# A change to a kernel

A Trainium2 kernel in raw Bass. Each change is traced through the code before it is run; then its result is given, and at the end why.

## The inputs

From the reference program:

~~~python
kernel_name = 'mk_sandwich_d1_jaxref_r8_4f4f7a'
_drawn_inputs = setup_inputs
def setup_inputs(seed: int=0):
    np.random.seed(seed)
    _w = jnp.asarray
    def _L0_attn_setup():
        import jax, jax.numpy as jnp
        import numpy as np
        B, S, D = (4, 128, 128)
        H, M = (16, 64)
        HD = D // H
        key = jax.random.key(seed)
        ks = jax.random.split(key, 8)
        return {'query': jax.random.normal(ks[0], (B, S, D), dtype=jnp.float32), 'w_qkv': jax.random.normal(ks[1], (3 * D, D), dtype=jnp.float32) * D ** (-0.5), 'b_qkv': jax.random.normal(ks[2], (3 * D,), dtype=jnp.float32) * 0.02, 'w_out': jax.random.normal(ks[3], (D, D), dtype=jnp.float32) * D ** (-0.5), 'b_out': jax.random.normal(ks[4], (D,), dtype=jnp.float32) * 0.02, 'freq_q': jax.random.normal(ks[5], (H, M, HD), dtype=jnp.float32), 'freq_k': jax.random.normal(ks[6], (H, M, HD), dtype=jnp.float32), 'freq_v': jax.random.normal(ks[7], (H, M, HD), dtype=jnp.float32)}
    _L0_attn_in = _L0_attn_setup()
    def _L0_ffn_setup():
        import jax, jax.numpy as jnp
        import numpy as np
        B, S, H, F, E, K = (2, 128, 128, 256, 8, 2)
        key = jax.random.key(seed)
        ks = jax.random.split(key, 5)
        scale_h = 1.0 / np.sqrt(H)
        scale_f = 1.0 / np.sqrt(F)
        return {'inputs': jax.random.normal(ks[0], (B, S, H), dtype=jnp.float32), 'router_w': jax.random.normal(ks[1], (H, E), dtype=jnp.float32) * scale_h, 'w1': jax.random.normal(ks[2], (E, H, F), dtype=jnp.float32) * scale_h, 'w3': jax.random.normal(ks[3], (E, H, F), dtype=jnp.float32) * scale_h, 'w2': jax.random.normal(ks[4], (E, F, H), dtype=jnp.float32) * scale_f}
    _L0_ffn_in = _L0_ffn_setup()
    _d = {'L0_attn_query': _L0_attn_in['query'], 'L0_attn_w_qkv': _L0_attn_in['w_qkv'], 'L0_attn_b_qkv': _L0_attn_in['b_qkv'], 'L0_attn_w_out': _L0_attn_in['w_out'], 'L0_attn_b_out': _L0_attn_in['b_out'], 'L0_attn_freq_q': _L0_attn_in['freq_q'], 'L0_attn_freq_k': _L0_attn_in['freq_k'], 'L0_attn_freq_v': _L0_attn_in['freq_v'], 'L0_ffn_router_w': _L0_ffn_in['router_w'], 'L0_ffn_w1': _L0_ffn_in['w1'], 'L0_ffn_w3': _L0_ffn_in['w3'], 'L0_ffn_w2': _L0_ffn_in['w2']}
    _x0 = _d['L0_attn_query']
    _d['L0_attn_query'] = jax.random.normal(jax.random.fold_in(jax.random.key(seed), 1), (8, 512, 128), dtype=_x0.dtype)
    del _x0
    return _d
def setup_inputs(seed=0):
    import zlib
    import numpy as np
    out = dict(_drawn_inputs(seed))
    spreads = {}
    factors = {'L0_attn_b_out': 3.857}
    for name, (base, spread) in spreads.items():
        noise = np.random.default_rng([zlib.crc32(name.encode()), seed]).standard_normal(out[name].shape)
        drawn = base * np.exp(spread * noise) if base else spread * noise
        out[name] = jnp.asarray(drawn.astype(out[name].dtype))
    for name, factor in factors.items():
        out[name] = (out[name] * factor).astype(out[name].dtype)
    return out
~~~

## The kernel

This version passes the check below. Parts that the changes do not touch are left out, as marked.

~~~python
from contextlib import ExitStack
import numpy as np
import concourse.bass as bass
from concourse import mybir
ALU = mybir.AluOpType
ACT = mybir.ActivationFunctionType
AX = mybir.AxisListType
F32 = mybir.dt.float32
F32R = mybir.dt.float32r
BF16 = mybir.dt.bfloat16
I32 = mybir.dt.int32
P = 128
B, S, D = 8, 512, 128
H, M, HD = 16, 64, 8
E, F = 8, 256
FC = F // P
EPS = 1e-5
CUT = float(S - M)
TS = S // P
SEQS = 2
NG = B // SEQS
TG = TS * SEQS
NT = NG * TG
STEP = 8
HALF = STEP // 2
AHEAD = 3
BATCHES = ((0, 1), (1, 3), (3, 4))
NB = len(BATCHES)
BT = [(end - first) * TG for first, end in BATCHES]
BTURNS = [-(-(2 * n + E - 1) // STEP) for n in BT]
FIRST = [sum(BTURNS[:r]) for r in range(NB)]
TURNS = sum(BTURNS)
MOST = max(BT)
ET = max(BTURNS) * STEP
RING = 2 * TG
ZT = 4
ZTURNS = BTURNS[0] + 1, BTURNS[0] + 1 + BT[0] // ZT
NTURNS = ZTURNS[1] + 1, ZTURNS[1] + 1 + BT[0] // ZT
LATE = FIRST[2] + 1
PARTS = ((TG, 3 * TG), (3 * TG, NT - 2), (NT - 2, NT))
OUTS = tuple((k, k + ZT) for k in range(0, NT - ZT, ZT)) + ((NT - ZT, NT - 2), (NT - 2, NT))
WAIT_START, WAIT_RED, WAIT_ATTENTION, WAIT_OF, WAIT_Z, WAIT_COUNTS = 100, 16, 36, 20, 16, 34
WAIT_LAST, WAIT_FIRST, WAIT_LOW = 16, 8, 10
BIG = 3.0e38
assert STEP % 2 == 0 and NTURNS[1] <= LATE <= TURNS - 1
def at_least(eng, sem, n):
    if isinstance(n, int) and n <= 0:
        return
    eng.wait_ge(sem, n)
def parts(widths):
    at, n = {}, 0
    for name, w in widths:
        at[name] = slice(n, n + w)
        n += w
    return at, n
FRONT, N_FRONT = parts([("ftab", TS * P), ("wqkv", 3 * D), ("ident", P), ("fq", D), ("fk", D), ("fv", D)])
BACK, N_BACK = parts([("ginv", S), ("wout", D), ("rw", E), ("tri", P), ("down", E), ("keep_small", E * TG), ("keep", E * MOST),
                      ("tile", ET * (E - 1))])
BIAS, N_BIAS = parts([("bqkv", 3 * D), ("bout", D)])
def build(nc, x_in, front_in, back_in, bias_in, w13_in, w2_in, out):
    with ExitStack() as ctx:
        ctx.enter_context(nc.allow_low_precision(reason="sums of small whole numbers, kept as integers"))
        def sb(name, shape, dt=F32):
            return ctx.enter_context(nc.sbuf_tensor(name, shape, dt))
        def bank(name):
            return ctx.enter_context(nc.psum_tensor(name, [P, 512], F32))
        def sem(name):
            return ctx.enter_context(nc.semaphore(name))
# ... lines 69 to 80 left out
        j_row = back[:, BACK["tile"]]
        bias = sb("bias", [1, N_BIAS])
        bout = bias[:, BIAS["bout"]]
        bqkv = sb("bqkv", [1, 3 * D])
        tri = sb("tri", [P, P], BF16)
        ones = sb("ones", [P, P], BF16)
        fold = sb("fold", [P, M])
        eps = sb("eps", [P, 1])
        fqk = sb("fqk", [P, D])
        w13 = sb("w13", [P, E * 2 * F])
# ... lines 91 to 111 left out
        NH = SEQS * H
# ... lines 113 to 127 left out
        sq2 = sb("sq2", [P, TG])
        var2 = sb("var2", [P, TG])
        sd2 = sb("sd2", [P, TG])
        r2 = sb("r2", [P, TG])
        st3 = sb("st3", [P, TG, 6])
# ... lines 133 to 171 left out
        before = sb("before", [1, ET * 7])
# ... lines 173 to 197 left out
        pair = [ctx.enter_context(nc.psum_tensor(f"pair{i}", [P, 2, 512], F32)) for i in range(4)]
# ... lines 199 to 202 left out
        xg, yg = ([nc.dram_tensor(f"{name}{r}", [BTURNS[r] * STEP * P, D], F32, kind="Internal").ap()
# ... lines 204 to 247 left out
        s_sq2 = sem("difference_squared2")
        s_var2 = sem("variance2")
        s_sd2 = sem("deviation2")
        s_r2 = sem("reciprocal2")
        s_x1 = sem("x1_ready")
# ... lines 253 to 262 left out
        s_xn2p = sem("xn2_turned")
        s_xn2t = sem("xn2t_copied")
        s_lg = sem("logits_done")
        s_top = sem("top2_steps")
        s_cnt = sem("counts_ready")
        s_last = sem("last_batch_copied")
        s_pfx = sem("prefix_done")
        s_rt = sem("route_steps")
        s_slots = sem("slots_ready")
        s_cols = sem("columns_ready")
        s_scat = [sem(f"rows_scattered_{r}") for r in range(NB)]
        s_gap = sem("gaps_ready")
        s_e2 = sem("gap_exp")
        s_wt = sem("weights_of_pairs")
        s_xeA = sem("rows_loaded_a")
        s_xeB = sem("rows_loaded_b")
        s_xt = sem("tile_turned")
        s_xh = sem("tile_high")
        s_xl = sem("tile_low")
        s_gu = sem("gate_up_done")
        s_silu = sem("silu_done")
        s_h = sem("hidden_ready")
        s_ht = sem("hidden_turned")
        s_hc = sem("hidden_copied")
        s_dn = sem("down_done")
        s_ye = sem("tile_out")
        s_stA = sem("tiles_stored_a")
        s_stB = sem("tiles_stored_b")
        s_gat = [sem("pair_gathered_even"), sem("pair_gathered_odd")]
        s_za = sem("first_weighted")
        s_z = sem("sum_ready")
        s_stz = sem("stats_z")
        s_halfz = sem("halves_joined_z")
        s_sqz = sem("difference_squared_z")
        s_sumz = sem("variance_summed_z")
        s_var = sem("variance_z")
        s_rz = sem("rsqrt_z")
        s_rz2 = sem("deviation_z_inverted")
        s_sdz = sem("deviation_z")
        s_cz = sem("shift_z")
        s_zn = sem("z_scaled")
        s_out = sem("out_ready")
        s_stored = sem("out_stored")
        x_dram = x_in.rearrange("(g t p) d -> g p t d", p=P, t=TG)
        out_dram = out.rearrange("(t p) d -> p t d", p=P)
        N_EXP = 2
        TOP, RT = 11, 11
        EARLY, PREFIX, ROUTED = 3, 9, 11
        block = ctx.enter_context(nc.Block())
        @block.sync
        def _(sp):
            for g in range(NG):
                at_least(sp, s_x, 16 * g)
                sp.dma_start(x[:, g * TG:(g + 1) * TG, :], x_dram[g]).then_inc(s_x, 16)
            sp.dma_start(w13[:], w13_in).then_inc(s_we, 16)
            sp.dma_start(w2[:].rearrange("p (e n) -> p e n", n=2 * F)[:, :, 0:FC * D],
                         w2_in.rearrange("p (e n) -> p e n", n=FC * D)).then_inc(s_we, 16)
            sp.wait_ge(s_zero, 1)
            for r in range(NB):
                for turn in range(BTURNS[r]):
                    part = xg[r][turn * STEP * P:(turn + 1) * STEP * P, :]
                    sp.dma_start(part.rearrange("(p j) d -> p (j d)", p=P), zero[:]).then_inc(s_xgz, 16)
            def batch_of(turn):
                return max(r for r in range(NB) if FIRST[r] <= turn)
            def tiles_of(dram, turn, half):
                r = batch_of(turn)
                at = ((turn - FIRST[r]) * STEP + half * HALF) * P
                return dram[r][at:at + HALF * P, :].rearrange("(j p) d -> p j d", p=P)
            def load(turn, half):
                if turn in FIRST:
                    r = batch_of(turn)
                    sp.wait_ge(s_scat[r], 16 * 2 * BT[r])
                at_least(sp, s_xt, STEP * (turn - 1) + HALF * (half + 1))
                sp.dma_start(xe[:, half * HALF:(half + 1) * HALF, :], tiles_of(xg, turn, half)).then_inc(
                    (s_xeA, s_xeB)[half], 16)
            def store(turn, half):
                sp.wait_ge(s_ye, STEP * turn + HALF * (half + 1))
                sp.dma_start(tiles_of(yg, turn, half), ye[:, half * HALF:(half + 1) * HALF, :]).then_inc(
                    (s_stA, s_stB)[half], 16)
            def store_out(k):
                first, end = OUTS[k]
                sp.wait_ge(s_out, end)
                sp.dma_start(out_dram[:, first:end, :], x[:, first:end, :]).then_inc(s_stored, 16)
            stored = 0
            load(0, 0)
            load(0, 1)
            for turn in range(TURNS):
                if turn < TURNS - 1:
                    load(turn + 1, 0)
                if turn:
                    store(turn - 1, 1)
                if turn < TURNS - 1:
                    load(turn + 1, 1)
                store(turn, 0)
                if turn > NTURNS[0] and stored < BT[0] // ZT:
# ... lines 358 to 365 left out
        def _(pool):
# ... lines 367 to 372 left out
            def scatter(r, t):
                k = BATCHES[r][0] * TG + t
                for i in range(2):
                    pool.indirect_dma_start(
                        out=xg[r], out_offset=bass.IndirectOffsetOnAxis(ap=slots[:, i, k:k + 1], axis=0),
                        in_=xn2[:, k, :], in_offset=None).then_inc(s_scat[r], 16)
            pool.wait_ge(s_xgz, 16 * TURNS)
            for r in range(NB):
                if r == 1:
                    pool.wait_ge(s_halves, 1)
                    pool.wait_ge(s_var3e, 1)
                    nc.gpsimd.tensor_tensor(r3[:], var3e[:], half[:], ALU.pow).then_inc(s_r3, 1)
                pool.wait_ge(s_slots, 2 * (r + 1))
                pool.wait_ge(s_xn2, BATCHES[r][1] * TG - (TS if r == NB - 1 else 0))
                if r == NB - 1:
                    pool.wait_ge(s_xn2v, TS)
                for t in range(BT[r]):
                    scatter(r, t)
            def gather(k, r):
                at_least(pool, s_z, k - RING + 1)
                at_least(pool, s_gat[k % 2], 32 * (k // 2))
                for i, y_ in enumerate((ya, yb)):
                    pool.indirect_dma_start(
                        out=y_[:, k % RING, :], out_offset=None, in_=yg[r],
                        in_offset=bass.IndirectOffsetOnAxis(ap=slots[:, i, k:k + 1], axis=0),
                    ).then_inc(s_gat[k % 2], 16)
            for r in range(NB):
                pool.wait_ge(s_stA, 16 * (FIRST[r] + BTURNS[r]))
                pool.wait_ge(s_stB, 16 * (FIRST[r] + BTURNS[r]))
                for k in range(BATCHES[r][0] * TG, BATCHES[r][1] * TG):
                    gather(k, r)
                if r == 0:
                    pool.wait_ge(s_var, 1)
                    nc.gpsimd.tensor_tensor(rz[:, 0:BT[0]], var[:, 0:BT[0]], half[:], ALU.pow).then_inc(s_rz, 1)
        @block.scalar
        def _(act):
            act.dma_start(front[:], front_in).then_inc(s_front, 16)
            act.dma_start(bias[:], bias_in).then_inc(s_bias, 16)
            act.dma_start(back[:], back_in).then_inc(s_back, 16)
            act.wait_ge(s_const, 1)
            def deviations1(part, n):
                act.wait_ge(s_var1, n)
                nc.scalar.activation(sd1[:, part], var1[:, part], ACT.Sqrt, bias=eps[:], scale=1.0 / D).then_inc(s_sd1, 1)
            def norm1(f, first, end):
                act.wait_ge(s_nm1, (1, 2, 2, 3)[f])
                for t in range(first, end):
                    n = f * TG + t
                    nc.scalar.activation(xn[:, t, :], x[:, n, :], ACT.Identity, bias=nm1[:, n:n + 1],
                                         scale=r1[:, n:n + 1]).then_inc(s_xn, 1)
            def norm3(b, first, end):
                act.wait_ge(s_nm3, b + 1)
                for t in range(first, end):
                    n = b * TG + t
                    nc.scalar.activation(xn2[:, n, :], x[:, n, :], ACT.Identity, bias=nm3[:, t:t + 1],
                                         scale=r3[:, t:t + 1]).then_inc(s_xn2, 1)
            def step(f, m, b):
                if f is not None:
                    act.wait_ge(s_dft, f + 1)
                    nc.scalar.activation(xft[:], dft_, ACT.Copy).then_inc(s_xft, 1)
                if f == 1:
                    deviations1(slice(3 * TG, NT), 3)
                if b is not None:
                    if b < NG - 1:
                        norm3(b, TS, TG)
                if m is not None:
                    act.wait_ge(s_var2, m + 1)
                    nc.scalar.activation(sd2[:], var2[:], ACT.Sqrt, bias=eps[:], scale=1.0 / D).then_inc(s_sd2, 1)
                if b is not None:
                    for q in range(SEQS):
                        act.wait_ge(s_xn2p, SEQS * b + q + 1)
                        nc.scalar.activation(xn2t[:, q, :], (pb[6 + q] if b == NG - 1 else turned3[q]), ACT.Copy).then_inc(s_xn2t, 1)
                if f is not None and 0 < f < NG - 1:
                    norm1(f + 1, 0, TS)
                if f is not None:
                    act.wait_ge(s_nmx, f + 1)
                    nc.scalar.activation(ex[:], small[0:NH, 0:M], ACT.Exp, bias=nmx[:], accum_out=exs[:]).then_inc(s_ex, 1)
                    nc.scalar.activation(ex0[:], nmx[:], ACT.Exp).then_inc(s_ex, 1)
                if f is not None and f + 1 < NG:
                    norm1(f + 1, TS if f else 0, TG)
                if m is not None and f is None:
                    high(0, 0)
                    high(1, 1)
                    act.wait_ge(s_gap, NG - 1)
                    nc.scalar.activation(e2[:, 0:NT - TG], gap[:, 0:NT - TG], ACT.Exp, scale=-1.0).then_inc(s_e2, 1)
                    silu(0, 0)
                if m is not None and f is not None:
                    act.wait_ge(s_var3, m + 1)
                    nc.scalar.activation(sd3[:], var3[:], ACT.Sqrt, bias=eps[:], scale=1.0 / D).then_inc(s_sd3, 1)
                if f is not None:
                    act.wait_ge(s_oftp, f + 1)
                    nc.scalar.activation(oft[:], of_t[:, 0:SEQS * P], ACT.Copy).then_inc(s_oft, 1)
                if m is not None:
                    norm3(m, 0, TS)
                if f is not None:
                    act.wait_ge(s_zp, f + 1)
                    nc.scalar.activation(zs[:], z_, ACT.Copy).then_inc(s_zs, 1)
            def high(j, k):
                act.wait_ge(s_xt, j + 1)
                nc.scalar.activation(xh[:, k % 2, :], pb[k % 2][:, 0:P], ACT.Copy).then_inc(s_xh, 1)
            def silu(j, k):
                act.wait_ge(s_gu, j + 1)
                nc.scalar.activation(gate[:, k % 2, :], pb[2 + k % 2][:, 0:F], ACT.Silu).then_inc(s_silu, 1)
            deviations1(slice(0, TG), 1)
            norm1(0, 0, TG)
            deviations1(slice(TG, 3 * TG), 2)
            step(0, None, None)
            step(1, 0, None)
            step(2, 1, 0)
            step(3, 2, 1)
            step(None, NG - 1, NG - 2)
            step(None, None, NG - 1)
            def hidden_out(j, k):
                act.wait_ge(s_ht, j + 1)
                nc.scalar.activation(hidt[:, k % 2, :], pb[4 + k % 2][:, 0:F], ACT.Copy).then_inc(s_hc, 1)
            def tile_out(j, k, turn):
                act.wait_ge(s_dn, j + 1)
                if k == 0:
                    at_least(act, s_stA, 16 * turn)
                if k == HALF:
                    at_least(act, s_stB, 16 * turn)
                nc.scalar.activation(ye[:, k, :], pb[6 + k % 2][:, 0:D], ACT.Copy).then_inc(s_ye, 1)
            def tile_step(j, k, turn, last=False):
                if not (last and k + 1 >= STEP):
                    hidden_out(j + 1, k + 1)
                if not (last and k + AHEAD + 1 >= STEP):
                    high(j + AHEAD + 1, k + AHEAD + 1)
                if not (last and k + AHEAD >= STEP):
                    silu(j + AHEAD, k + AHEAD)
                tile_out(j, k, turn)
# ... lines 502 to 506 left out
            for k in range(STEP):
                tile_step(k, k, 0)
            with act.Fori(1, TURNS - 1) as turn:
                for k in range(STEP):
                    tile_step(turn * STEP + k, k, turn)
            for k in range(STEP):
                tile_step((TURNS - 1) * STEP + k, k, TURNS - 1, last=True)
            act.wait_ge(s_gap, NG)
            nc.scalar.activation(e2[:, NT - TG:], gap[:, NT - TG:], ACT.Exp, scale=-1.0).then_inc(s_e2, 1)
            for i, (first, end) in enumerate(PARTS):
                act.wait_ge(s_sumz, i + 2)
                nc.scalar.activation(sdz[:, first:end], varz[:, first:end], ACT.Sqrt, bias=eps[:],
                                     scale=1.0 / D).then_inc(s_sdz, 1)
                act.wait_ge(s_cz, 2 * (i + 2))
                for k in range(first, end):
                    nc.scalar.activation(zn[:, k, :], za[:, k, :], ACT.Identity, bias=shift[:, k:k + 1],
                                         scale=rz[:, k:k + 1]).then_inc(s_zn, 1)
        @block.vector
        def _(dve):
            V = nc.vector
            V.memset(eps[:], EPS).then_inc(s_const, 1)
            V.memset(ones[:], 1.0).then_inc(s_const, 1)
            def wide(v, n):
                return v.unsqueeze(2).broadcast_to([v.shape[0], v.shape[1], n])
            def every(v, n):
                return v.unsqueeze(1).broadcast_to([v.shape[0], n, v.shape[1]])
            def row(buf, k):
                return buf[:, bass.ds(k, 1), :].rearrange("p a d -> p (a d)")
            def hold(sem_, n):
                dve.wait_ge(sem_, n)
                dve.sem_inc(s_held, 1)
            def moments(st, mean, dif, m2, sq, var_, s_half, s_sq, s_var_, n):
                V.tensor_tensor(mean, st[:, :, 1], st[:, :, 4], ALU.add).then_inc(s_half, 1)
                V.tensor_tensor(dif, st[:, :, 1], st[:, :, 4], ALU.subtract).then_inc(s_half, 1)
                V.tensor_tensor(m2, st[:, :, 2], st[:, :, 5], ALU.add).then_inc(s_half, 1)
                dve.wait_ge(s_half, 3 * n)
                V.scalar_tensor_tensor(sq, dif, D / 4.0, dif, ALU.mult, ALU.mult).then_inc(s_sq, 1)
                dve.wait_ge(s_sq, n)
                V.tensor_tensor(var_, sq, m2, ALU.add).then_inc(s_var_, 1)
            def centre1(first, end, n):
                for g in range(first, end):
                    hold(s_x, 16 * (g + 1))
                    for t in range(g * TG, (g + 1) * TG):
                        V.bn_stats(st1[:, t, :], x[:, t, :]).then_inc(s_st1, 1)
                part = slice(first * TG, end * TG)
                dve.wait_ge(s_st1, end * TG)
                moments(st1[:, part, :], mean1[:, part], dif1[:, part], m2_1[:, part], sq1[:, part], var1[:, part],
                        s_half1, s_sq1, s_var1, n)
            def scales1(first, end, n):
                part = slice(first * TG, end * TG)
                dve.wait_ge(s_sd1, n)
                V.reciprocal(r1[:, part], sd1[:, part]).then_inc(s_r1, 1)
                dve.wait_ge(s_r1, n)
                V.scalar_tensor_tensor(nm1[:, part], mean1[:, part], -0.5, r1[:, part], ALU.mult,
                                       ALU.mult).then_inc(s_nm1, 1)
                dve.wait_ge(s_nm1, n)
            def step(f, m, b):
                if m is not None:
                    for t in range(TG):
                        if t % TS == 0:
                            hold(s_y, SEQS * m + t // TS + 1)
                        V.bn_stats(st2[:, t, :], y[:, t // TS, t % TS * P:(t % TS + 1) * P]).then_inc(s_st2, 1)
                    dve.wait_ge(s_st2, TG * (m + 1))
                    moments(st2, mean2[:], dif2[:], m2_2[:], sq2[:], var2[:], s_half2, s_sq2, s_var2, m + 1)
                if f is not None:
                    filtered(f)
                if f == 0:
                    scales1(1, 3, 2)
                if m is not None:
                    dve.wait_ge(s_sd2, m + 1)
                    V.reciprocal(r2[:], sd2[:]).then_inc(s_r2, 1)
                    dve.wait_ge(s_r2, m + 1)
                    V.scalar_tensor_tensor(shift2[:, m * TG:(m + 1) * TG], mean2[:], -0.5, r2[:],
                                           ALU.mult, ALU.mult)
                if f is None:
                    for i in range(2 * TG - TOP + 1):
                        residual_piece(m, i)
                    top2(b)
                for t in range(TG + 1) if f is not None else ():
                    if m is not None:
                        residual(m, t)
                    if f is not None and t == 1:
                        largest(f)
                    if f is not None and t == 2:
                        negated(f)
                    if f == 0 and t == 3:
                        centre1(3, NG, 3)
                    if f is not None and t == 4:
                        total(f)
                    if f is not None and t == 5:
                        inverted(f)
                    if f is not None and t == 6:
                        weighted(f)
                if f == 1:
                    scales1(3, NG, 3)
                if m is not None:
                    dve.wait_ge(s_st3, TG * (m + 1))
                    moments(st3, mean3[:], dif3[:], m2_3[:], sq3[:], var3[:], s_half3, s_sq3, s_var3, m + 1)
                if f is not None:
                    spread(f)
                if m is not None and f is None:
                    dve.wait_ge(s_var3, NG)
                    V.tensor_scalar(var3e[:], var3[:], 1.0 / D, EPS, ALU.mult, ALU.add).then_inc(s_var3e, 1)
                if m is not None and f is not None:
                    inverted3(m)
                    shifts3(m)
                if b is not None and f is not None:
                    top2(b)
                for r in range(NB):
                    if b is not None and b + 1 == BATCHES[r][1]:
                        route(r)
            def x1_of(m, t):
                V.scalar_tensor_tensor(row(x, m * TG + t), y[:, t // TS, t % TS * P:(t % TS + 1) * P],
                                       r2[:, t:t + 1], row(x, m * TG + t), ALU.mult, ALU.add).then_inc(s_x1, 1)
            def x1_moments(m, t):
                hold(s_x1, m * TG + t + 1)
                V.bn_stats(st3[:, t, :], row(x, m * TG + t)).then_inc(s_st3, 1)
            def residual(m, t):
                if t < TG:
                    x1_of(m, t)
                if t > 0:
                    x1_moments(m, t - 1)
            def residual_piece(m, i):
                t = (i + 1) // 2
                if i == 0 or i % 2 == 1 and t < TG:
                    x1_of(m, t)
                else:
                    x1_moments(m, (i - 1) // 2)
            def last_norm3(i):
                if i < 2:
                    low(i, i)
                if i == 4:
                    shifts3(NG - 1)
                if i == RT - 2:
                    piece(0)
                if i == 5:
                    dve.wait_ge(s_nm3, NG)
                if 5 <= i < 5 + TS:
                    t = TS + i - 5
                    n = (NG - 1) * TG + t
                    V.tensor_scalar(xn2[:, n, :], x[:, n, :], r3[:, t:t + 1], nm3[:, t:t + 1], ALU.mult,
                                    ALU.add).then_inc(s_xn2v, 1)
            def inverted3(m):
                dve.wait_ge(s_sd3, m + 1)
                V.reciprocal(r3[:], sd3[:]).then_inc(s_r3, 1)
            def shifts3(m):
                dve.wait_ge(s_r3, m + 1)
                V.scalar_tensor_tensor(nm3[:], mean3[:], -0.5, r3[:], ALU.mult, ALU.mult).then_inc(s_nm3, 1)
            def filtered(f):
                dve.wait_ge(s_qkvp, SEQS * (f + 1))
                V.tensor_tensor(qw[:], qkv[:, :, 0:D], every(fqk[:], SEQS), ALU.mult).then_inc(s_qw, 1)
                V.tensor_tensor(vw[:], qkv[:, :, 2 * D:3 * D], every(fv, SEQS), ALU.mult).then_inc(s_vw, 1)
                dve.wait_ge(s_qw, f + 1)
                V.tensor_tensor(prod[:], qw[:], qkv[:, :, D:2 * D], ALU.mult).then_inc(s_prod, 1)
                dve.wait_ge(s_prod, f + 1)
                V.tensor_reduce(red[:], prod[:].rearrange("p s (h e) -> p (s h) e", e=HD), AX.X,
                                ALU.add).then_inc(s_red, 1)
            def largest(f):
                dve.wait_ge(s_sc, f + 1)
                V.tensor_reduce(mx[:], small[0:NH, 0:M], AX.X, ALU.max).then_inc(s_mx, 1)
            def negated(f):
                dve.wait_ge(s_mx, f + 1)
                V.tensor_scalar(nmx[:], mx[:], 0.0, -1.0, ALU.max, ALU.mult).then_inc(s_nmx, 1)
            def total(f):
                dve.wait_ge(s_ex, 2 * (f + 1))
                V.scalar_tensor_tensor(tot[:], ex0[:], CUT, exs[:], ALU.mult, ALU.add).then_inc(s_tot, 1)
            def inverted(f):
                dve.wait_ge(s_tot, f + 1)
                V.reciprocal(rtot[:], tot[:]).then_inc(s_rtot, 1)
            def weighted(f):
                dve.wait_ge(s_rtot, f + 1)
                V.tensor_scalar(attn[:], every(ex[:], 2), rtot[:, 0:1], None, ALU.mult).then_inc(s_attn, 1)
            def spread(f):
                dve.wait_ge(s_at, f + 1)
                dve.wait_ge(s_vw, f + 1)
                V.tensor_tensor(of[:].rearrange("p s (h e) -> p (s h) e", e=HD),
                                vw[:].rearrange("p s (h e) -> p (s h) e", e=HD),
                                wide(small[:, M:M + NH], HD), ALU.mult).then_inc(s_of, 1)
            def low(j, k):
                dve.wait_ge(s_xh, j + 1)
                V.tensor_tensor(xl[:, k % 2, :], pb[k % 2][:, 0:P], xh[:, k % 2, :].bitcast(F32),
                                ALU.subtract).then_inc(s_xl, 1)
            def hidden(j, k):
                dve.wait_ge(s_silu, j + 1)
                V.tensor_tensor(hid[:, k % 2, :], pb[2 + k % 2][:, F:2 * F], gate[:, k % 2, :],
                                ALU.mult).then_inc(s_h, 1)
            def piece(i):
                if i % 2 == 0:
                    hidden(i // 2, i // 2)
                else:
                    low(i // 2 + 2, i // 2 + 2)
            def place(b):
                return (b - max(first for first, _ in BATCHES if first <= b)) * TG
            def top2(b):
                dve.wait_ge(s_lg, b + 1)
                logits = (last_logits[:] if b == NG - 1 else route_[:, 0:TG * E]).rearrange("p (t e) -> p t e", e=E)
                n = TOP * b
                at = place(b)
                oh1_, oh2_ = oh1[:, at:at + TG, :], oh2[:, at:at + TG, :]
                def then(ins):
                    nonlocal n
                    ins.then_inc(s_top, 1)
                    if b == NG - 2 and n % TOP < TOP - 1:
                        residual_piece(NG - 1, 2 * TG - TOP + 1 + n % TOP)
                    if b == NG - 1 and n % TOP % 2 == 1:
                        piece(EARLY + n % TOP // 2)
                    n = n + 1
                    dve.wait_ge(s_top, n)
                then(V.tensor_reduce(m1[:], logits, AX.X, ALU.max))
                then(V.tensor_tensor(eq[:], logits, wide(m1[:], E), ALU.is_equal))
                then(V.tensor_tensor(eqd[:], eq[:], every(e_down, TG), ALU.mult))
                then(V.tensor_reduce(i1[:], eqd[:], AX.X, ALU.max))
                then(V.tensor_tensor(oh1_, every(e_down, TG), wide(i1[:], E), ALU.is_equal))
                then(V.scalar_tensor_tensor(rest[:], oh1_, -BIG, logits, ALU.mult, ALU.add))
                then(V.tensor_reduce(m2[:], rest[:], AX.X, ALU.max))
                then(V.tensor_tensor(eq[:], rest[:], wide(m2[:], E), ALU.is_equal))
                then(V.tensor_tensor(eqd[:], eq[:], every(e_down, TG), ALU.mult))
                then(V.tensor_reduce(i2[:], eqd[:], AX.X, ALU.max))
                then(V.tensor_tensor(oh2_, every(e_down, TG), wide(i2[:], E), ALU.is_equal))
                V.tensor_tensor(gap[:, bass.ds(b * TG, TG)], m1[:], m2[:], ALU.subtract).then_inc(s_gap, 1)
                for r in range(NB):
                    if b + 1 == BATCHES[r][1]:
                        V.tensor_tensor(cnt[:, 0:E * BT[r]].rearrange("p (e t) -> p t e", t=BT[r]),
                                        oh1[:, 0:BT[r], :], oh2[:, 0:BT[r], :], ALU.add).then_inc(s_cnt, 1)
            def route(r):
                n, nt = RT * r, BT[r]
                first, tiles_of_batch = BATCHES[r][0] * TG, BTURNS[r] * STEP
                def then(ins):
                    nonlocal n
                    ins.then_inc(s_rt, 1)
                    if r == 1:
                        last_norm3(n % RT)
                    if r == NB - 1 and ROUTED + n % RT < 2 * (STEP + AHEAD) - 1:
                        piece(ROUTED + n % RT)
                    n = n + 1
                    dve.wait_ge(s_rt, n)
                def flat(v):
                    return v[:, 0:E * nt]
                def by_expert(v):
                    return flat(v).rearrange("p (e t) -> p e t", t=nt)
                def by_tile(v):
                    return flat(v).rearrange("p (e t) -> p t e", t=nt)
                if r == NB - 1:
                    prefix, totals = last_sums[:, 0, :], last_sums[:, 1, :]
                else:
                    prefix, totals = route_[:, 64:64 + E * nt], route_[:, 64 + E * MOST:64 + E * MOST + E * nt]
                    dve.wait_ge(s_pfx, r + 1)
                then(V.tensor_tensor_scan(flat(inc), t_keep[nt], totals, 0.0, ALU.mult, ALU.add))
                then(V.tensor_scalar(up[:], by_expert(inc)[:, :, nt - 1], float(P - 1), None, ALU.add))
                then(V.tensor_scalar(tiles[:], up[:], 7, None, ALU.arith_shift_right))
                then(V.tensor_tensor_scan(cum[:], ones[:, 0:E], tiles[:], 0.0, ALU.mult, ALU.add))
# ... lines 758 to 778 left out
            dve.wait_ge(s_bias, 16)
            V.tensor_scalar(bqkv[:], bias[:, BIAS["bqkv"]], float(S), None, ALU.mult).then_inc(s_const, 1)
            dve.wait_ge(s_fqk, 1)
            centre1(1, 3, 2)
# ... lines 783 to 788 left out
            def weights(part, n):
                dve.wait_ge(s_e2, n)
                V.tensor_scalar(e2p[:, part], e2[:, part], 1.0, None, ALU.add).then_inc(s_wt, 1)
                dve.wait_ge(s_wt, 3 * n - 2)
                V.reciprocal(wt1[:, part], e2p[:, part]).then_inc(s_wt, 1)
                dve.wait_ge(s_wt, 3 * n - 1)
                V.tensor_tensor(wt2[:, part], wt1[:, part], e2[:, part], ALU.mult).then_inc(s_wt, 1)
                dve.wait_ge(s_wt, 3 * n)
            def first_row(k, odd):
                dve.wait_ge(s_gat[odd], (k >> 1) * 32 + 32)
                V.tensor_scalar(row(za, k), row(ya, wrap(k)), wt1[:, bass.ds(k, 1)], None, ALU.mult).then_inc(s_za, 1)
            def second_row(k):
                dve.wait_ge(s_za, k + 1)
                V.scalar_tensor_tensor(row(za, k), row(yb, wrap(k)), wt2[:, bass.ds(k, 1)], row(za, k),
                                       ALU.mult, ALU.add).then_inc(s_z, 1)
            def sum_moments(k):
                hold(s_z, k + 1)
                V.bn_stats(row(stz, k), row(za, k)).then_inc(s_stz, 1)
            def wrap(k):
                return k & (RING - 1)
            def variances(n, first, end):
                part = slice(first, end)
                dve.wait_ge(s_stz, end)
                moments(stz[:, part, :], meanz[:, part], difz[:, part], m2_z[:, part], sqz[:, part],
                        varz[:, part], s_halfz, s_sqz, s_sumz, n + 1)
            def inverted_deviations(n, first, end):
                part = slice(first, end)
                dve.wait_ge(s_sdz, n)
                V.reciprocal(rz[:, part], sdz[:, part]).then_inc(s_rz2, 1)
                dve.wait_ge(s_rz2, n)
            def shifts(n, first, end):
                part = slice(first, end)
                V.scalar_tensor_tensor(cz[:, part], meanz[:, part], -0.5, rz[:, part], ALU.mult,
                                       ALU.mult).then_inc(s_cz, 1)
                dve.wait_ge(s_cz, 2 * n + 1)
                V.tensor_tensor(shift[:, part], cz[:, part], shift2[:, part], ALU.add).then_inc(s_cz, 1)
            def norm_of(n):
                variances(n, *PARTS[n - 1])
                inverted_deviations(n, *PARTS[n - 1])
                shifts(n, *PARTS[n - 1])
            def added(k):
                dve.wait_ge(s_zn, k + 1)
                V.tensor_tensor(x[:, k, :], zn[:, k, :], x[:, k, :], ALU.add).then_inc(s_out, 1)
            def scaled(k):
                V.scalar_tensor_tensor(row(zn, k), row(za, k), rz[:, bass.ds(k, 1)], row(x, k), ALU.mult,
                                       ALU.add).then_inc(s_zn, 1)
            def shifted(k):
                dve.wait_ge(s_zn, k + 1)
                V.tensor_scalar(row(x, k), row(zn, k), shift[:, bass.ds(k, 1)], None, ALU.add).then_inc(s_out, 1)
            def sums_of(tiles_, finished=()):
                n = len(tiles_)
                for i in range(n + 2):
                    for k in finished[2 * i:2 * i + 2]:
                        added(k)
                    if i < n:
                        first_row(tiles_[i], tiles_[i] % 2)
                    if 0 <= i - 1 < n:
                        second_row(tiles_[i - 1])
                    if 0 <= i - 2 < n:
                        sum_moments(tiles_[i - 2])
            def turn_of(turn, summed=None, normed=None, last=False):
                for k in range(STEP):
# ... lines 851 to 862 left out
                    if normed is not None and k % 2 == 1:
                        shifted(normed + k // 2)
            step(None, NG - 1, NG - 2)
            for i in range(1, EARLY):
                piece(i)
            dve.wait_ge(s_lg, NG)
            V.tensor_copy(last_logits[:], pb[6][:, 0:TG * E]).then_inc(s_last, 1)
            dve.wait_ge(s_last, 1)
            top2(NG - 1)
            for i in range(EARLY + TOP // 2, ROUTED):
                piece(i)
                if i == PREFIX:
# ... lines 875 to 909 left out
        def _(pe):
            T = nc.tensor
            def keep_busy(n, bank_):
                for _ in range(n):
                    T.matmul(bank_[:, 512 - P:512], ones[:], ones[:], start=True, stop=True)
# ... lines 915 to 918 left out
            def turn3(b, banks=turned3):
                for q in range(SEQS):
                    if b == NG - 1 and q == 1:
                        pe.wait_ge(s_xn2v, TS)
                    else:
                        pe.wait_ge(s_xn2, TG * b + TS * (q + 1))
                    for t in range(TS):
                        ins = T.transpose(banks[q][:, t * P:(t + 1) * P], xn2[:, b * TG + q * TS + t, :], ident)
                    ins.then_inc(s_xn2p, 1)
            def logits(b, bank_):
                for q in range(SEQS):
                    pe.wait_ge(s_xn2t, SEQS * b + q + 1)
                    for t in range(TS):
                        n = q * TS + t
                        ins = T.matmul(bank_[:, n * E:(n + 1) * E], xn2t[:, q, t * P:(t + 1) * P], rw,
                                       start=True, stop=True)
                ins.then_inc(s_lg, 1)
            def sums(r, prefix, totals):
                pe.wait_ge(s_cnt, r + 1)
                flat = cnt[:, 0:E * BT[r]]
                T.matmul(prefix, tri[:], flat, start=True, stop=True)
                T.matmul(totals, ones[:], flat, start=True, stop=True).then_inc(s_pfx, 1)
            def transform(f, q):
                pe.wait_ge(s_xn, TG * f + TS * (q + 1))
                for t in range(TS):
                    ins = T.matmul(dft_[:, q * P:(q + 1) * P], xn[:, q * TS + t, :], ftab[:, t, :],
                                   start=(t == 0), stop=(t == TS - 1))
                if q == SEQS - 1:
                    ins.then_inc(s_dft, 1)
            def step(f, m, b):
                if m is not None:
                    keep_busy(WAIT_Z, pb[4])
                    pe.wait_ge(s_zs, m + 1)
                    for q in range(SEQS):
                        for t in range(TS):
                            ins = T.matmul(y[:, q, t * P:(t + 1) * P], ginv[:, t * P:(t + 1) * P], zs[:, q, :],
                                           start=True, stop=True)
                        ins.then_inc(s_y, 1)
                if f is not None:
                    for q in range(SEQS):
                        T.matmul(qkv[:, q, 0:3 * D], ident[0:1, :], bqkv[:], start=True, stop=False)
                    pe.wait_ge(s_xft, f + 1)
                    for q in range(SEQS):
                        T.matmul(qkv[:, q, 0:3 * D], xft[:, q, :], wqkv, start=False, stop=True).then_inc(s_qkvp, 1)
                if b is not None:
                    turn3(b)
                if f is not None:
                    keep_busy(WAIT_RED, pb[1])
                    pe.wait_ge(s_red, f + 1)
                    T.matmul(small[0:NH, 0:M], red[:], fold[:], start=True, stop=True).then_inc(s_sc, 1)
                if b is not None:
                    at_least(pe, s_slots, 2 * sum(end <= b for _, end in BATCHES))
                    logits(b, route_)
                if f is not None and f + 1 < NG:
                    transform(f + 1, 0)
                if f is not None:
                    keep_busy(WAIT_ATTENTION, pb[0])
                    pe.wait_ge(s_attn, f + 1)
                    T.matmul(small[:, M:M + NH], attn[:].rearrange("h a m -> h (a m)"), ident[0:NH, 0:NH],
                             start=True, stop=True).then_inc(s_at, 1)
                    keep_busy(WAIT_OF, pb[0])
                    pe.wait_ge(s_of, f + 1)
                    for q in range(SEQS):
                        ins = T.transpose(of_t[:, q * P:(q + 1) * P], of[:, q, :], ident)
                    ins.then_inc(s_oftp, 1)
                if f is not None and f + 1 < NG:
                    transform(f + 1, 1)
                if f is not None:
                    for q in range(SEQS):
                        T.matmul(z_[:, q * P:(q + 1) * P], ident[0:1, :], bout, start=True, stop=False)
                        if q == 0:
                            pe.wait_ge(s_oft, f + 1)
                        ins = T.matmul(z_[:, q * P:(q + 1) * P], oft[:, q, :], wout, start=False, stop=True)
                    ins.then_inc(s_zp, 1)
                if f is None:
                    keep_busy(WAIT_COUNTS, pb[4])
                    turned(0, 0, 0)
                    turned(1, 1, 0)
                    keep_busy(WAIT_LOW, pb[4])
                for r in range(NB):
                    if b is not None and b + 1 == BATCHES[r][1]:
                        sums(r, route_[:, 64:64 + E * BT[r]], route_[:, 64 + E * MOST:64 + E * (MOST + BT[r])])
            def turned(j, k, turn):
                if k % STEP == 0:
                    pe.wait_ge(s_xeA, 16 * (turn + 1))
                if k % STEP == HALF:
                    pe.wait_ge(s_xeB, 16 * (turn + 1))
                T.transpose(pb[k % 2][:, 0:P], xe[:, k % STEP, :], ident).then_inc(s_xt, 1)
            cols = [pe.alloc_register(f"columns_{k}") for k in range(STEP + AHEAD)]
            def experts_of(turn, n):
                pe.load(cols[0:n], columns[0:1, bass.ds(turn * STEP, n)])
                return [pe.snap(r, min_val=0, max_val=(E - 1) * 2 * F) for r in cols[0:n]]
            def gate_up(j, k, col):
                pe.wait_ge(s_xl, j + 1)
                out_, c = pb[2 + k % 2][:], k % 2
                hi, lo = w13h[:, bass.ds(col, 2 * F)], w13l[:, bass.ds(col, 2 * F)]
                T.matmul(out_, xh[:, c, :], hi, start=True, stop=False)
                T.matmul(out_, xh[:, c, :], lo, start=False, stop=False)
                T.matmul(out_, xl[:, c, :], hi, start=False, stop=True).then_inc(s_gu, 1)
            transform(0, 0)
# ... lines 1019 to 1024 left out
            step(3, 2, 1)
            step(None, NG - 1, NG - 2)
            def hidden_turned(j, k):
                pe.wait_ge(s_h, j + 1)
                for c in range(FC):
                    ins = T.transpose(pb[4 + k % 2][:, c * P:(c + 1) * P], hid[:, k % 2, c * P:(c + 1) * P], ident)
                ins.then_inc(s_ht, 1)
            def down(j, k, col):
                pe.wait_ge(s_hc, j + 1)
                for c in range(FC):
                    ins = T.matmul(pb[6 + k % 2][:, 0:D], hidt[:, k % 2, c * P:(c + 1) * P],
                                   w2[:, bass.ds(col + c * D, D)], start=(c == 0), stop=(c == FC - 1))
                ins.then_inc(s_dn, 1)
            def transposes(j, k, turn, last=False):
                if not (last and k + 1 >= STEP):
                    hidden_turned(j + 1, k + 1)
                if not (last and k + AHEAD + 1 >= STEP):
                    turned(j + AHEAD + 1, k + AHEAD + 1, turn + (k + AHEAD + 1) // STEP)
            def products(j, k, exp, last=False):
                if not (last and k + AHEAD >= STEP):
                    gate_up(j + AHEAD, k + AHEAD, exp[k + AHEAD])
                down(j, k, exp[k])
# ... lines 1047 to 1052 left out
            keep_busy(WAIT_LAST, pb[4])
            turn3(NG - 1, (pb[6], pb[7]))
            turned(2, 2, 0)
            hidden_turned(0, 0)
            logits(NG - 1, pb[6])
            turned(3, 3, 0)
            gate_up(2, 2, exp[2])
# ... lines 1060 to 1079 left out
def kernel(L0_attn_query, L0_attn_w_qkv, L0_attn_b_qkv, L0_attn_w_out, L0_attn_b_out, L0_attn_freq_q,
# ... lines 1081 to 1084 left out
    def both_halves(w):
        w = np.transpose(np.asarray(w), (1, 0, 2)).reshape(M, D)
        return np.concatenate([w, w], axis=0)
# ... lines 1088 to 1094 left out
    back = {"ginv": ftab.T, "wout": w_out.T, "rw": np.asarray(L0_ffn_router_w),
            "tri": np.triu(np.ones((P, P), f32), 1), "down": np.tile(8 - np.arange(E, dtype=f32), (P, 1)),
            "keep_small": np.tile((np.arange(TG) > 0).astype(f32), (P, E)),
            "keep": np.tile((np.arange(MOST) > 0).astype(f32), (P, E)), "tile": np.tile(tile.astype(f32), (P, 1))}
    bias = np.concatenate([np.asarray(L0_attn_b_qkv), np.asarray(L0_attn_b_out)])[None]
    w1, w3, w2 = (np.asarray(w) for w in (L0_ffn_w1, L0_ffn_w3, L0_ffn_w2))
    arrays = {
        "query": np.asarray(L0_attn_query).reshape(B * S, D),
        "front": np.concatenate([front[name] for name in FRONT], axis=1),
        "back": np.concatenate([back[name] for name in BACK], axis=1),
        "bias": bias,
        "w13": np.concatenate([w1, w3], axis=2).transpose(1, 0, 2).reshape(D, E * 2 * F),
        "w2": w2.reshape(E, FC, P, D).transpose(2, 0, 1, 3).reshape(P, E * FC * D),
# ... lines 1108 to 1110 left out
    for name, a in arrays.items():
        ins[f"in_{name}"] = np.ascontiguousarray(a)
        args.append(nc.dram_tensor(f"in_{name}", a.shape, mybir.dt.from_np(a.dtype), kind="ExternalInput").ap())
    out = nc.dram_tensor("out_x", (B * S, D), F32, kind="ExternalOutput").ap()
# ... lines 1115 to 1118 left out
~~~

## The check

Each version is built for the chip and then run in the instruction-level simulator with its race detector on. The run must end, and the outputs must be finite and agree with the reference within bounds. A version can fail by a data race, a semaphore race, a deadlock, NaN or inf, wrong values, a read of memory that it has not written, or a refusal by the build. The simulator fills memory that was never written with NaN and refuses most reads of bytes that still belong to an earlier tile.

## Change 1, to the kernel above

~~~diff
--- before.py
+++ after.py
@@ -307,6 +307,7 @@
         out_dram = out.rearrange("(t p) d -> p t d", p=P)
         N_EXP = 2
         TOP, RT = 11, 11
+        LEAD = 2
         EARLY, PREFIX, ROUTED = 3, 9, 11
         block = ctx.enter_context(nc.Block())
         @block.sync
@@ -419,6 +420,9 @@
                     n = f * TG + t
                     nc.scalar.activation(xn[:, t, :], x[:, n, :], ACT.Identity, bias=nm1[:, n:n + 1],
                                          scale=r1[:, n:n + 1]).then_inc(s_xn, 1)
+            def deviations2(m):
+                act.wait_ge(s_var2, m + 1)
+                nc.scalar.activation(sd2[:], var2[:], ACT.Sqrt, bias=eps[:], scale=1.0 / D).then_inc(s_sd2, 1)
             def norm3(b, first, end):
                 act.wait_ge(s_nm3, b + 1)
                 for t in range(first, end):
@@ -434,13 +438,14 @@
                 if b is not None:
                     if b < NG - 1:
                         norm3(b, TS, TG)
-                if m is not None:
-                    act.wait_ge(s_var2, m + 1)
-                    nc.scalar.activation(sd2[:], var2[:], ACT.Sqrt, bias=eps[:], scale=1.0 / D).then_inc(s_sd2, 1)
+                if m is not None and f is not None:
+                    deviations2(m)
                 if b is not None:
                     for q in range(SEQS):
                         act.wait_ge(s_xn2p, SEQS * b + q + 1)
                         nc.scalar.activation(xn2t[:, q, :], (pb[6 + q] if b == NG - 1 else turned3[q]), ACT.Copy).then_inc(s_xn2t, 1)
+                if m is not None and f is None:
+                    deviations2(m)
                 if f is not None and 0 < f < NG - 1:
                     norm1(f + 1, 0, TS)
                 if f is not None:
@@ -579,9 +584,11 @@
                     V.scalar_tensor_tensor(shift2[:, m * TG:(m + 1) * TG], mean2[:], -0.5, r2[:],
                                            ALU.mult, ALU.mult)
                 if f is None:
-                    for i in range(2 * TG - TOP + 1):
+                    for i in range(LEAD):
                         residual_piece(m, i)
                     top2(b)
+                    for i in range(LEAD + TOP, 2 * TG):
+                        residual_piece(m, i)
                 for t in range(TG + 1) if f is not None else ():
                     if m is not None:
                         residual(m, t)
@@ -706,8 +713,8 @@
                 def then(ins):
                     nonlocal n
                     ins.then_inc(s_top, 1)
-                    if b == NG - 2 and n % TOP < TOP - 1:
-                        residual_piece(NG - 1, 2 * TG - TOP + 1 + n % TOP)
+                    if b == NG - 2:
+                        residual_piece(NG - 1, LEAD + n % TOP)
                     if b == NG - 1 and n % TOP % 2 == 1:
                         piece(EARLY + n % TOP // 2)
                     n = n + 1
~~~

### Trace

1. Hunks in order.
 - A constant `LEAD = 2` is added.
 - ACT gains `deviations2(m)`: wait `s_var2 >= m+1`, Sqrt of `var2` into `sd2`, increment `s_sd2`.
 - ACT `step`: with `f` set, `deviations2` stays ahead of the `xn2t` copies. With `f is None` it moves behind them (reads `turned3`, writes `xn2t`, increments `s_xn2t`).
 - DVE `step`, `f is None`: residual pieces 0..1, then `top2(b)`, then pieces 13..15.
 - DVE `top2`, `b == NG - 2`: each of the 11 `then` calls issues piece `LEAD + n % TOP`.

2. Piece coverage. TG=8 gives 2*TG=16 pieces. The old code ran range(6), pieces 0..5, then 6..15 for n%11 in 0..9. The new code runs 0, 1, then 2..12, then range(13,16).
 - i=0 and i=1 are x1_of(3,0) and x1_of(3,1).
 - i=2 is x1_moments(3,0), and i=7 is x1_of(3,4).
 - i=12 is x1_moments(3,5), and i=13 is x1_of(3,7).
 - i=14 is x1_moments(3,6). i=15 has t=8, so it is x1_moments(3,7).
 Every tile appears once in each role. `hold(s_x1, m*TG+t+1)` for t=7 waits for 32, which piece 13 supplies ahead of piece 15. `dve.wait_ge(s_st3, 32)` follows all sixteen. The counts agree.

3. Is `n % TOP` right at b=2? n starts at 22, and `then` uses n%11 = 0..10 before adding one, so the last call issues piece 12. Piece calls touch `x`, `y`, `r2` and `st3`, while `top2` touches `m1`, `eq`, `eqd`, `i1`, `oh1`, `rest`, `m2` and others. The `moments` call uses `m2_3`, a separate name. No operand is shared.

4. Does a late x1_of(3,7) read `y` after PE has overwritten it? Piece 13 now follows the `s_cnt` increment, so PE's `sums(1, ...)` may run beside it, writing `route_`. The old code already let PE's `logits(2, route_)` run beside reads of `y`, because PE waited on nothing that follows x1_of. `y` and `route_` are therefore not in one bank. `turn3(3, (pb[6], pb[7]))` needs `s_xn2` from norm3(3), which needs `s_nm3 >= 4` from `shifts3(3)` inside route(1), after all pieces. `gate_up(0)` needs `s_xl`, first given by `low` inside route(1). This suspicion closes on the DVE program order and those waits.

5. Can the moved Sqrt deadlock? ACT in step(None,3,2) runs norm3(2,4,8), waiting `s_nm3 >= 3`, given in DVE step(3,2,1). It then waits `s_xn2p >= 5` and `>= 6`. PE gives these from turn3(2), after `s_zs >= 4` (end of ACT step(3,2,1)) and `s_xn2 >= 20` and `>= 24`. None needs `s_sd2 = 4`. Then `deviations2(3)` waits `s_var2 >= 4`, which DVE gives after bn_stats of `y`. DVE waits `s_sd2 >= 4` before `top2(2)`. No cycle forms.

6. Is ACT's earlier read of `turned3` a bank conflict with DVE reading `y`? PE's turn3(2) writes those banks straight after `s_y`, unordered with DVE's bn_stats of `y`, in the passing version. That pair would already have conflicted if the banks were shared, so the ACT read adds none.

7. What did the old order of Sqrt and `xn2t` carry for PE? The old ACT waited `s_var2 >= 4` before incrementing `s_xn2t` to 5 and 6. `s_var2 = 4` comes from DVE step(None,3,2), which follows all of DVE step(3,2,1) in program order. So PE's `pe.wait_ge(s_xn2t, SEQS * b + q + 1)` inside `logits(2, route_)` meant that DVE had passed `top2(1)`. The moved Sqrt removes that edge.

8. Does anything else protect `route_` columns 0..63 between `top2(1)` and `logits(2, route_)`?
 - The reader in `top2(1)` is `logits = route_[:, 0:TG * E]`, read by the first reduce, the `is_equal`, and the sixth operation writing `rest`. It is called late in DVE step(3,2,1), after `inverted3(2)` and `shifts3(2)`.
 - The writer is `T.matmul(bank_[:, n * E:(n + 1) * E], ..., start=True)` with n=0..7, covering the same 64 columns.

9. The waits before that writer, one at a time.
 - `at_least(pe, s_slots, 2 * sum(end <= b ...))`: the ends are 1, 3, 4 and b=2, so the value is 2. Route(0) meets it in DVE step(2,1,0), before `top2(1)`.
 - `s_zs >= 4`: ACT's copy of `z_` for f=3. It goes back through `s_zp`, `s_oft` and `s_oftp` to `s_of = 4` in `spread(3)`, before `top2(1)`. ACT has also passed `s_nm3 >= 3` by then, from `shifts3(2)`, again before `top2(1)`.
 - `s_xn2 >= 20` and `24`: ACT norm3(2, ...), which waits only on `s_nm3 >= 3`.
 - `s_xn2t >= 5` and `6`: ACT waits on `s_xn2p`, which rests on those `s_xn2` values.
 No chain reaches an event after the reads of `top2(1)`.

10. Do other turns share the hole? For b=1, `logits(1, route_)` has `s_slots >= 2`, after route(0), and the Sqrt stays ahead of `xn2t` there. For b=3 the logits go to pb[6]. Only b=2 is open.

11. Can hardware order close it? The Trainium skill's architecture page says engines run in parallel and synchronize only through semaphores. The PSUM page adds that a TensorE write and a VectorE access in one bank and quadrant at once are a collision. Here DVE's serial chain of eleven operations in `top2(1)` can still be running while PE goes through y, turn3(2) and logits(2). If the write lands first, batch 1 is also routed by batch 2's logits, but the unordered pair comes before that effect.

12. Left-out parts of route, turn_of and kernel cannot add a wait to the printed PE `step`, `logits` or ACT `step`. The piece reordering is sound. The moved Sqrt leaves `route_` with an unordered DVE read and PE write at b=1 to b=2. The forecast is a data race on PSUM, reported first by the race detector, with wrong routing possible only as a consequence.

Verdict before the run: it fails with a data race (chance of passing: 5 in 100).

### Result

The version failed with a data race.

~~~text
PsumBankConflict: PSUM bank conflict (core 0): PE WRITE(pair2) and the earlier DVE READ(pair2) both use PSUM bank 5, partitions 0-31, and nothing orders them: the earlier instruction is DVE instruction #247 and engine PE is only synchronized with DVE instructions through #241.
Prior Instruction I-1499 : DVE TensorScalarPtr wait:S[top2_steps]>=16 out=[dt.float32@rest_set:[[64, 128], [1, 64]]] in=[dt.float32@oh1_set:[[128, 128], [1, 64]], -300000000000000000000000000000000000000, dt.float32@pair2_set+512:[[1024, 128], [1, 64]]] op0=AluOpType.mult reverse0=False op1=AluOpType.add reverse1=False apply_transpose=False is_tensor_scalar_addr=False is_scalar_tensor_tensor=True is_tensor_tensor_scan=False negate_second_output=False  update:S[top2_steps]++1
Current Instruction I-3225 :  PE Matmult wait:S[xn2t_copied]>=5 out=[dt.float32@pair2_set+512:[[1024, 128], [1, 8]]] in=[dt.float32@back_set+640:[[1256, 128], [1, 8]], dt.float32@xn2t_set:[[1024, 128], [1, 128]]] start_tensor_calc=True stop_tensor_calc=True tile_size=(128, 128) tile_position=(0, 0) 
~~~

## Trying a fix

Steps 7 to 9 found this fault. The DVE read waits `top2_steps` >= 16 = 11 + 5, the sixth operation of `top2(1)`; the PE write, behind `xn2t_copied` >= 5, is the first matmul of `logits(2, route_)`. PE needs its own wait on `s_top`.

~~~diff
--- before.py
+++ after.py
@@ -976,4 +976,5 @@
                 if b is not None:
                     at_least(pe, s_slots, 2 * sum(end <= b for _, end in BATCHES))
+                    at_least(pe, s_top, TOP * b)
                     logits(b, route_)
                 if f is not None and f + 1 < NG:
~~~

For b=2 PE waits for 22, the last increment of `top2(1)`, after all three reads of `route_`. The later increments come from the same serial chain, so none races with the wait. `top2(1)` needs `s_lg >= 2`, which PE gave one step earlier, so no cycle forms. For b=0 nothing is emitted, and for b=1 route(0) already follows 11. The remaining risk is a hidden conflict over `y`, whose bank is not printed; step 4 makes it unlikely. Chance of passing: 92 in 100.

The patched version passed the check.

The run confirms that the wait removes the conflict in the simulator; the patched version was not run on a chip. The patch cures the fault and keeps the moved pieces and the moved Sqrt. A wait on `s_top` is one way to restore the order, not the only one: any chain of waits that follows the sixth operation of `top2(1)` would do, as the old place of the Sqrt did. The patch orders slightly more than it must: 17 at b=2 would already cover the last read of the logits, and 22 also waits for the five operations after it. At b=1 the wait is redundant behind `s_slots`, provided that `s_slots` is incremented in `route(0)`; those increments are in left-out lines.

## Why change 1 failed

The deciding rule is that accesses by two engines to one PSUM bank and quadrant must be ordered, in this kernel by a chain of semaphore waits; here PE's write needs such a chain from DVE's last read of the logits. The Trainium skill's page "Trainium Architecture — The Big Picture" gives its ground: engines run in parallel and synchronize only through semaphores. Before the change, the Sqrt's wait on `s_var2` protected the logits columns. On a chip an overlap could raise the collision of step 11, with wrong read data.

The trace in hindsight. The forecast before the first run was right. Steps 7 to 9 decided it: step 7 named the lost edge, step 8 found the reader, and step 9 followed each remaining wait to an event before the reads. Step 10 rests, for b=1, on increments of `s_slots` that are in left-out lines. Steps 4 and 6 rest on the earlier version passing, because the bank assignments are left out. The patched version passed with the pieces and the Sqrt where the change put them, which supports both steps in the simulator.

To carry over. When a wait on one engine is moved behind that engine's semaphore increments, list which later accesses on other engines relied on those increments, and check that each is still ordered, by some chain of waits, with the earlier accesses that it conflicts with: those to the same bytes where one of the two writes, and in PSUM those by another engine to the same bank and quadrant.
